# A change to a kernel

A Trainium2 kernel in raw Bass. Each change is traced through the code before it is run; then its result is given, and at the end why.

## The inputs

From the reference program:

~~~python
kernel_name = 'mk_metaformer_d1_conv_nchw768_r4_2f63f2'
_drawn_inputs = setup_inputs
def setup_inputs(seed: int=0):
    np.random.seed(seed)
    _w = jnp.asarray
    def _rec_inputs():
        import jax
        import jax.numpy as jnp
        _gk = jax.random.key(seed)
        x = -0.0002221 + 1 * jax.random.normal(jax.random.fold_in(_gk, 1), (8, 192, 16, 16), jnp.float32)
        return x
    x = _rec_inputs()
    def _L0_conv_setup():
        import jax, jax.numpy as jnp
        import numpy as np
        K = 7
        PAD = K // 2
        EPS = 1e-12
        def _offsets():
            offs = []
            offs += [(i, i) for i in range(K)]
            offs += [(i, K // 2) for i in range(K)]
            offs += [(i, K - 1 - i) for i in range(K)]
            offs += [(K // 2, i) for i in range(K)]
            return offs
        key = jax.random.key(seed)
        k1, k2, k3 = jax.random.split(key, 3)
        B, C, H, W = (8, 192, 16, 16)
        OUT_C = 192
        feature = jax.random.normal(k1, (B, C, H, W), dtype=jnp.float32)
        conv_w = jax.random.normal(k2, (OUT_C, C + 4 * K), dtype=jnp.float32) * 0.02
        conv_b = jax.random.normal(k3, (OUT_C,), dtype=jnp.float32) * 0.02
        return {'feature': feature, 'conv_w': conv_w, 'conv_b': conv_b}
    _L0_conv_all = _L0_conv_setup()
    _L0_conv_in = {k: v for k, v in _L0_conv_all.items() if k in ('conv_w', 'conv_b')}
    del _L0_conv_all
    def _L0_ffn_setup():
        import jax, jax.numpy as jnp
        import numpy as np
        E = 8
        TOP_K = 2
        CAP_RATIO = 1.2
        key = jax.random.key(seed)
        k1, k2, k3, k4 = jax.random.split(key, 4)
        B, L, D, H = (2, 512, 192, 512)
        x = jax.random.normal(k1, (B, L, D), dtype=jnp.float32)
        Wg = jax.random.normal(k2, (D, E), dtype=jnp.float32) * 0.02
        W1 = jax.random.normal(k3, (E, D, 2 * H), dtype=jnp.float32) * 0.02
        W2 = jax.random.normal(k4, (E, H, D), dtype=jnp.float32) * 0.02
        return {'x': x, 'Wg': Wg, 'W1': W1, 'W2': W2}
    _L0_ffn_all = _L0_ffn_setup()
    _L0_ffn_in = {k: v for k, v in _L0_ffn_all.items() if k in ('Wg', 'W1', 'W2')}
    del _L0_ffn_all
    return {'x': x, 'L0_conv_conv_w': _L0_conv_in['conv_w'], 'L0_conv_conv_b': _L0_conv_in['conv_b'], 'L0_ffn_Wg': _L0_ffn_in['Wg'], 'L0_ffn_W1': _L0_ffn_in['W1'], 'L0_ffn_W2': _L0_ffn_in['W2']}
def setup_inputs(seed=0):
    import zlib
    import numpy as np
    out = dict(_drawn_inputs(seed))
    spreads = {}
    factors = {'L0_conv_conv_b': 2.894, 'L0_ffn_Wg': 5.361, 'L0_ffn_W1': 4.639, 'L0_ffn_W2': 4.642}
    for name, (base, spread) in spreads.items():
        noise = np.random.default_rng([zlib.crc32(name.encode()), seed]).standard_normal(out[name].shape)
        drawn = base * np.exp(spread * noise) if base else spread * noise
        out[name] = jnp.asarray(drawn.astype(out[name].dtype))
    for name, factor in factors.items():
        out[name] = (out[name] * factor).astype(out[name].dtype)
    return out
~~~

## The kernel

This version passes the check below. Parts that the changes do not touch are left out, as marked.

~~~python
from contextlib import ExitStack
import numpy as np
import concourse.bass as bass
from concourse import mybir
F32 = mybir.dt.float32
F32R = mybir.dt.float32r
BF16 = mybir.dt.bfloat16
U32 = mybir.dt.uint32
I32 = mybir.dt.int32
ALU = mybir.AluOpType
ACT = mybir.ActivationFunctionType
AX_X = mybir.AxisListType.X
P = 128
IMAGES, C, SIDE = 8, 192, 16
PIXELS = SIDE * SIDE
TOKENS = IMAGES * PIXELS
CB = C - P
TILES = 4
GROUP = TILES * P
GROUPS = TOKENS // GROUP
K = 7
PAD = K // 2
NCORR = 4 * K
REACH = PAD * SIDE + PAD
SPAN = 2 * REACH + 1
SEEN = P + REACH
WIN = P + 2 * REACH
SKEW = WIN + 1
E, TOPK, H = 8, 2, 512
CAP = int(1.2 * TOKENS / E)
CHUNK = CAP + CAP % 2
CHUNKS = [(0, CHUNK), (CHUNK, 2 * CHUNK)]
USED = TOPK * CHUNK
SLOT_TILES = -(-USED // P)
SLOTS = SLOT_TILES * P
FRONT_TILES = -(-CHUNK // P)
ROW_DIFF, ROW_X = 0, 1
ROW_B = ROW_X + P
ROW_B2 = ROW_X + C
ROW = ROW_B2 + CB
NH = H // P
NW = C + 2 * E
TABLE = E * SLOT_TILES
C_IDENT = 0
C_UPPER = C_IDENT + P
C_IOTA = C_UPPER + P
C_MASK = C_IOTA + P
C_TOK = C_MASK + TILES * NCORR
C_SIGN = C_TOK + GROUPS * TILES * TOPK
C_SPARE = C_SIGN + SLOT_TILES
C_LIST = C_SPARE + TABLE
C_ALL = C_LIST + TILES * TOPK
def constants():
    c = np.zeros((P, C_ALL), np.float32)
    p = np.arange(P)
    c[:, C_IDENT:C_IDENT + P] = np.eye(P)
    c[:, C_UPPER:C_UPPER + P] = p[:, None] < p[None, :]
    c[:, C_IOTA:C_IOTA + P] = np.arange(P)
    offsets = [(i, i) for i in range(K)] + [(i, PAD) for i in range(K)]
    offsets += [(i, K - 1 - i) for i in range(K)] + [(PAD, i) for i in range(K)]
    for t in range(TILES):
        pixel = (t * P + p) % PIXELS
        for n, (r, s) in enumerate(offsets):
            y, x = pixel // SIDE + r - PAD, pixel % SIDE + s - PAD
            c[:, C_MASK + t * NCORR + n] = (y >= 0) & (y < SIDE) & (x >= 0) & (x < SIDE)
    for t in range(GROUPS * TILES):
        for k in range(TOPK):
            c[:, C_TOK + t * TOPK + k] = t * P + p + 1
            c[:, C_LIST + t % TILES * TOPK + k] = k * CHUNK
    for t in range(SLOT_TILES):
        c[:, C_SIGN + t] = np.where(t * P + p < CHUNK, -1.0, 1.0)
    for n in range(TABLE):
        c[:, C_SPARE + n] = TOKENS + n % SLOT_TILES * P + p + 1
    return c
class Count:
    def __init__(self, base):
        self.base, self.n = base, 0
    def up(self):
        self.n += 1
        return 1
    @property
    def now(self):
        return self.base + self.n
def metaformer_kernel(nc, x, conv_wt, conv_w, wg, w1, w2, consts, out):
    gram_dram = nc.dram_tensor("gram_dram", [GROUPS, TILES, P * SKEW], F32, kind="Internal").ap()
    rows_dram = nc.dram_tensor("rows_dram", [TOKENS, ROW], F32, kind="Internal").ap()
    with ExitStack() as ctx:
        def sb(name, shape, dt=F32):
            return ctx.enter_context(nc.sbuf_tensor(name, shape, dt))
        def sem(name):
            return ctx.enter_context(nc.semaphore(name))
        bank = [ctx.enter_context(nc.psum_tensor(f"bank{i}", [P, 512], F32)) for i in range(2)]
        low = ctx.enter_context(nc.psum_tensor("low", [P, 1024], F32))
        bank += [low[:, 0:512], low[:, 512:1024]]
        bank.append(ctx.enter_context(nc.psum_tensor("bank4", [P, 512], F32)))
        both = ctx.enter_context(nc.psum_tensor("both", [P, 1024], F32))
        bank += [both[:, 0:512], both[:, 512:1024]]
        bank.append(ctx.enter_context(nc.psum_tensor("bank7", [P, 512], F32)))
        conv_out = [o[:, :].rearrange("p (t n) -> p t n", t=TILES) for o in (both, both, low, both)]
        cst = sb("cst", [P, C_ALL])
        ident = cst[:, C_IDENT:C_IDENT + P]
        iota = cst[:, C_IOTA:C_IOTA + P]
        mask = cst[:, C_MASK:C_TOK].rearrange("p (t n) -> p t n", t=TILES)
        sign = cst[:, C_SIGN:C_SPARE]
        spare = cst[:, C_SPARE:C_LIST]
        list_at = cst[:, C_LIST:C_ALL]
        before = sb("before", [P, P], BF16)
        ones = sb("ones", [P, P], BF16)
        eps_c = sb("eps_c", [P, 1])
        eps_t = sb("eps_t", [P, 1])
        ones_f = sb("ones_f", [P, P])
        conv_a = sb("conv_a", [P, NW])
        conv_b = sb("conv_b", [CB + NCORR + 1, NW])
        back_a = sb("back_a", [P, C + NCORR + 1])
        back_b = sb("back_b", [CB, C + NCORR + 1])
        wg_a = sb("wg_a", [P, E])
        wg_b = sb("wg_b", [CB, E])
        def pair(name, shape, dt=F32):
            return [sb(f"{name}{b}", shape, dt) for b in range(2)]
        NT = GROUPS * TILES
        xt = sb("xt", [P, NT, C])
        f = pair("f", [P, TILES, C])
        fc = pair("fc", [P, TILES, CB + NCORR + 1])
        ct = sb("ct", [CB + NCORR + 1, GROUP])
        gram = pair("gram", [P, TILES, WIN])
        near = pair("near", [P, TILES, SPAN])
        picked = sb("picked", [P, TILES, NCORR])
        stat_a = sb("stat_a", [P, NT, 6])
        mv_a = sb("mv_a", [P, NT, 2])
        stat_b = sb("stat_b", [P, NT, 6])
        mv_b = sb("mv_b", [P, NT, 2])
        sd_a = sb("sd_a", [P, NT])
        len_a = sb("len_a", [P, NT])
        rstd_a = sb("rstd_a", [P, NT])
        len_c = sb("len_c", [P, NT])
        q_a = sb("q_a", [P, NT])
        shift_a = sb("shift_a", [P, NT])
        norm = sb("norm", [P, NT])
        inv_norm = sb("inv_norm", [P, NT])
        sd_b = sb("sd_b", [P, NT])
        rstd_b = sb("rstd_b", [P, NT])
        shift_b = sb("shift_b", [P, NT])
        warm = sb("warm", [P, 1])
        row = [sb(f"row{g}", [P, TILES, ROW_B2]) for g in range(GROUPS)]
        part = sb("part", [P, TILES, E])
        score = sb("score", [P, TILES, E])
        gap = sb("gap", [P, TILES])
        unit = sb("unit", [P, TILES])
        top = sb("top", [P, TILES, 8])
        top_e = sb("top_e", [P, TILES, 8], U32)
        onehot = sb("onehot", [P, TILES, TOPK, E], BF16)
        seen = sb("seen", [P, GROUPS, TOPK * E], BF16)
        chosen = sb("chosen", [P, TOPK * E])
        place_e = sb("place_e", [P, TILES * TOPK, E])
# ... lines 155 to 178 left out
        wt = [sb(f"wt{b}", [P, SLOT_TILES]) for b in range(2)]
        ft_a = [sb(f"ft_a{g}", [P, GROUP])[:, :] for g in range(GROUPS)]
        ft_b = [sb(f"ft_b{g}", [P, GROUP])[:, :] for g in range(2)]
        ft_b.append(rows[0][:, :, :].rearrange("p t r -> p (t r)")[:, 0:GROUP])
# ... lines 183 to 191 left out
        y = sb("y", [P, SLOT_TILES, C])
        x_in = [sem(f"x_in{g}") for g in range(GROUPS)]
        cst_in = sem("cst_in"); conv_in = sem("conv_in"); gate_in = sem("gate_in")
        w_in = [sem(f"w_in{b}") for b in range(2)]
# ... lines 196 to 198 left out
        f_back = sem("f_back"); front_turned = sem("front_turned"); ft_front = sem("ft_front"); tail_front = sem("tail_front")
        fc_copied = sem("fc_copied"); f_turned = sem("f_turned"); ft_ready = sem("ft_ready")
        gram_done = sem("gram_done"); gram_sb = sem("gram_sb")
        gram_out = [[sem(f"gram_out{h}_{b}") for b in range(2)] for h in range(2)]
        near_in = [sem(f"near_in{b}") for b in range(2)]
# ... lines 204 to 216 left out
        y_done = sem("y_done"); y_half = sem("y_half"); y_ready = sem("y_ready"); added = sem("added")
        block = ctx.enter_context(nc.Block(no_gpsimd_drain=True))
        W_LOADS = 16 * 4
        HT = NH * 2
        def pieces(b):
            r2, w2 = raw_2[b][:, :].rearrange("p (k n) -> p k n", k=NH), w_2[b]
            halves = [slice(0, H), slice(H, 2 * H)]
            return ([(raw_b[b][:, h], hi_b[b][:, h], lo_b[b][:, h]) for h in halves]
                    + [(raw_a[b][:, h], hi_a[b][:, h], lo_a[b][:, h]) for h in halves]
                    + [(r2[:, k, :], w2[:, k, 0, :], w2[:, k, 1, :]) for k in (slice(0, NH // 2), slice(NH // 2, NH))])
        TABLE_AT = TILES * TOPK * E
        ROW_STORES = 2 * (GROUPS + 1)
        PIECES, W1_PIECES = 6, 4
        HI_AT = {0: 0, 2: 1, 3: 2, 5: 3, 6: 4}
        LO_AT = {1: 0, 3: 1, 4: 2, 6: 3}
        BLOCKS = [(c, j) for c in range(2) for j in range(NH)]
        REST_B = 2 * P
        def go_cut(go):
            if go == 0:
                return 0, FRONT_TILES, 0, FRONT_TILES * P, bank[7], 0
            return FRONT_TILES, SLOT_TILES, FRONT_TILES * P, USED, bank[6], REST_B
        Y_BANK = [4, 5, 2, 3, 4]
        def load_w1(queue, e, b):
            w1e = w1[bass.ds(e, 1), :, :].rearrange("e k n -> (e k) n")
            queue.dma_start(raw_b[b][0:CB, :], w1e[P:C, :]).then_inc(w_in[b], 16)
            queue.dma_start(raw_b[b][CB:P, :], w1e[P:C, :]).then_inc(w_in[b], 16)
            queue.dma_start(raw_a[b][:, :], w1e[0:P, :]).then_inc(w_in[b], 16)
        def load_w2(queue, e, b):
            w2e = w2[bass.ds(e, 1), :, :].rearrange("e (k p) n -> (e p) k n", p=P)
            queue.dma_start(raw_2[b][:, :].rearrange("p (k n) -> p k n", k=NH), w2e).then_inc(w_in[b], 16)
        def alone(eng):
            eng.sem_inc(passed, 1)
        def experts(eng, run):
            run(0, 0, 0, True, False)
            with eng.Fori(0, (E - 2) // 2) as j:
                run(j * 2 + 1, j, 1, False, False)
                run(j * 2 + 2, j + 1, 0, False, False)
            run(E - 1, (E - 1) // 2, (E - 1) % 2, False, True)
        @block.sync
        def _(sp):
            xv = x.rearrange("(t p) c -> p t c", p=P)
            ov = out[0:TOKENS, :].rearrange("(t p) c -> p t c", p=P)
            def load_x(g):
                tiles = slice(g * TILES, (g + 1) * TILES)
                sp.dma_start(xt[:, tiles, :], xv[:, tiles, :]).then_inc(x_in[g], 16)
            load_x(0)
            sp.dma_start(cst[:, :], consts).then_inc(cst_in, 16)
            load_x(1)
            sp.dma_start(wg_a[:, :], wg[0:P, :]).then_inc(gate_in, 16)
            sp.dma_start(wg_b[:, :], wg[P:, :]).then_inc(gate_in, 16)
            sp.dma_start(back_a[:, :], conv_w[0:P, :]).then_inc(gate_in, 16)
            sp.dma_start(back_b[:, :], conv_w[P:, :]).then_inc(gate_in, 16)
            sp.dma_start(conv_a[:, 0:C], conv_wt[0:P, :]).then_inc(conv_in, 16)
            sp.dma_start(conv_b[:, 0:C], conv_wt[P:, :]).then_inc(conv_in, 16)
            load_x(2)
            load_x(3)
            def gram_round(g):
                b, turn = g % 2, g // 2
                for h in range(2):
                    sp.wait_ge(gram_sb, 2 * g + h + 1)
                    sp.dma_start(gram_dram[g, 2 * h:2 * h + 2, 0:P * WIN].rearrange("t (p w) -> p t w", w=WIN),
                                 gram[b][:, 2 * h:2 * h + 2, :]).then_inc(gram_out[h][b], 16)
                if g >= 2:
                    sp.wait_ge(corr_ready, g - 1)
                for h in range(2):
                    sp.wait_ge(gram_out[h][b], 16 * (turn + 1))
                    sp.dma_start(near[b][:, 2 * h:2 * h + 2, :],
                                 gram_dram[g, 2 * h:2 * h + 2, :].rearrange("t (p s) -> p t s", s=SKEW)[:, :, 0:SPAN]
                                 ).then_inc(near_in[b], 16)
            def store_x1(g):
                sp.wait_ge(x1_ready, g + 1)
                tiles = slice(g * TILES, (g + 1) * TILES)
                sp.dma_start(ov[:, tiles, :], xt[:, tiles, :]).then_inc(x1_out, 16)
            def store_rows(g):
                to = rows_dram[g * GROUP:(g + 1) * GROUP, :].rearrange("(t p) r -> p t r", p=P)
                sp.wait_ge(tn_ready, g + 1)
                for h in range(2) if g + 1 == GROUPS else (1,):
                    t = slice(2 * h, 2 * h + 2) if g + 1 == GROUPS else slice(0, TILES)
                    sp.wait_ge(tn_half, 2 * g + h + 1)
                    sp.dma_start(to[:, t, 0:ROW_B2], row[g][:, t, :]).then_inc(rows_out, 16)
                    sp.dma_start(to[:, t, ROW_B2:], row[g][:, t, ROW_B:]).then_inc(rows_out, 16)
            gram_round(0)
            gram_round(1)
            gram_round(2)
            store_x1(0)
            store_rows(0)
            gram_round(3)
            store_x1(1)
            store_rows(1)
            store_x1(2)
            store_rows(2)
            store_rows(3)
            store_x1(3)
            sp.wait_ge(rows_in[1][1], 16 * (SLOT_TILES - FRONT_TILES))
            def expert(e, half, b, first, last):
                if last or first:
                    return
                sp.wait_ge(w_lo, PIECES * e)
                load_w1(sp, e + 1, 1 - b)
                load_w2(sp, e + 1, 1 - b)
            experts(sp, expert)
            sp.wait_ge(x1_out, 16 * GROUPS)
            sp.wait_ge(added, 16 * SLOT_TILES * E)
        @block.gpsimd
        def _(pool):
            G = nc.gpsimd
            G.memset(eps_c[:, :], 1e-6)
            G.memset(eps_t[:, :], 1e-5)
            G.memset(ones[:, :], 1.0)
            G.memset(ones_f[:, :], 1.0)
            G.memset(seen[:, 0, :], 0.0)
            G.memset(conv_b[:, C + E:], 0.0).then_inc(fills, 1)
            for g in range(GROUPS):
                G.memset(ft_b[g], 0.0).then_inc(blank, 1)
            for b in range(2):
                edges = gram[b][:, :, :].rearrange("p t w -> p (t w)")
                for h in range(2):
                    at = 2 * h * WIN
                    G.memset(edges[:, at:at + REACH], 0.0)
                    G.memset(edges[:, at + REACH + 2 * SEEN:at + 2 * WIN], 0.0).then_inc(blank, 1)
            def copy_f(g):
                pool.wait_ge(f_ready, g + 1)
                if g < 2:
                    pool.wait_ge(f_back, g + 1)
                if g >= 2:
                    pool.wait_ge(c_turned, g - 1)
                G.tensor_copy(fc[g % 2][:, :, 0:CB], f[g % 2][:, :, P:C]).then_inc(fc_copied, 1)
            def masked_inverse(g):
                pool.wait_ge(norm_ready, g + 1)
                if g >= 1:
                    pool.wait_ge(corr_ready, g)
                inv = inv_norm[:, g * TILES:(g + 1) * TILES].unsqueeze(2)
                G.tensor_tensor(picked[:, :, :], mask, inv.broadcast_to([P, TILES, NCORR]),
                                ALU.mult).then_inc(picked_ready, 1)
                if g >= 2:
                    pool.wait_ge(c_turned, g - 1)
                G.tensor_copy(fc[g % 2][:, :, CB + NCORR:], inv)
            def correlations(g):
                b = g % 2
                pool.wait_ge(picked_ready, g + 1)
                pool.wait_ge(near_in[b], 32 * (g // 2 + 1))
                for n, (start, pitch) in enumerate([(0, SIDE + 1), (PAD, SIDE),
                                                    (2 * PAD, SIDE - 1), (PAD * SIDE, 1)]):
                    last = G.tensor_tensor(fc[b][:, :, CB + n * K:CB + (n + 1) * K],
                                           near[b][:, :, start:start + (K - 1) * pitch + 1:pitch],
                                           picked[:, :, n * K:(n + 1) * K], ALU.mult)
                last.then_inc(corr_ready, 1)
# ... lines 364 to 376 left out
            def gather(e):
                b = e % 2
                if e >= 2:
                    pool.wait_ge(rows_turned, 2 * (e - 1))
                    pool.wait_ge(arg_ready, e - 1)
                for t in range(SLOT_TILES):
                    n = e * SLOT_TILES + t
                    G.indirect_dma_start(
                        out=rows[b][:, t, :], out_offset=None, in_=rows_dram,
                        in_offset=bass.IndirectOffsetOnAxis(ap=source[:, n:n + 1], axis=0)).then_inc(rows_in[b][t // FRONT_TILES], 16)
# ... lines 387 to 390 left out
            pool.wait_ge(source_ready, 2)
            pool.wait_ge(x1_out, 16 * GROUPS)
            for e in range(E):
                if e + 2 < E:
# ... lines 395 to 406 left out
        def _(s):
            def tiles(g):
                return slice(g * TILES, (g + 1) * TILES)
            def deviation(g):
                s.wait_ge(var_a, g + 1)
                nc.scalar.activation(sd_a[:, tiles(g)], mv_a[:, tiles(g), 1], ACT.Sqrt, bias=eps_c[:, :])
                nc.scalar.activation(len_a[:, tiles(g)], mv_a[:, tiles(g), 1], ACT.Sqrt,
                                     scale=float(C)).then_inc(sqrt_a, 1)
            def features(g):
                s.wait_ge(q_ready, g + 1)
                if g >= 2:
                    s.wait_ge(f_turned, g - 1)
                    s.wait_ge(fc_copied, g - 1)
                for t in range(2 if g < 2 else TILES):
                    n = g * TILES + t
                    last = nc.scalar.activation(f[g % 2][:, t, :], xt[:, n, :], ACT.Identity,
                                                bias=shift_a[:, n:n + 1], scale=q_a[:, n:n + 1])
                last.then_inc(f_ready, 1)
            def take_features(g):
                if g == 0:
                    s.wait_ge(front_turned, 1)
                    nc.scalar.copy(ft_a[g][:, 0:2 * P], bank[0][:, 0:2 * P]).then_inc(ft_front, 1)
                    s.wait_ge(f_turned, 1)
                    nc.scalar.copy(ft_a[g][:, 2 * P:], bank[5][:, 0:2 * P]).then_inc(ft_ready, 1)
                    return
                s.wait_ge(f_turned, g + 1)
                s.wait_ge(blank, g + 1)
                nc.scalar.copy(ft_a[g], bank[0][:, :])
                nc.scalar.copy(ft_b[g][0:CB, :], bank[1][0:CB, :]).then_inc(ft_ready, 1)
            def take_gram(g, halves=(0, 1)):
                to = gram[g % 2][:, :, :].rearrange("p t w -> p (t w)")
                for h in halves:
                    if g == 0 and h == 0:
                        s.wait_ge(blank, 2 * GROUPS)
                    if g >= 2:
                        s.wait_ge(gram_out[h][g % 2], 16 * (g // 2))
                    s.wait_ge(gram_done, 2 * g + h + 1)
                    at = 2 * h * WIN + REACH
                    nc.scalar.copy(to[:, at:at + 2 * SEEN].rearrange("p (t w) -> p t w", t=2),
                                   bank[2 + h][:, :].rearrange("p (t w) -> p t w", t=2)[:, :, 0:SEEN]).then_inc(gram_sb, 1)
            def take_corr(g):
                s.wait_ge(c_turned, g + 1)
                nc.scalar.copy(ct[:, :], bank[4][0:CB + NCORR + 1, :]).then_inc(ct_ready, 1)
            def deviation_b(g):
                s.wait_ge(var_b, g + 1)
                nc.scalar.activation(sd_b[:, tiles(g)], mv_b[:, tiles(g), 1], ACT.Sqrt,
                                     bias=eps_t[:, :]).then_inc(sqrt_b, 1)
            def normed(g):
                s.wait_ge(shift_ready, g + 1)
                for n in range(g * TILES, (g + 1) * TILES):
                    done = nc.scalar.activation(row[g][:, n - g * TILES, ROW_X:ROW_B2], xt[:, n, :], ACT.Identity,
                                                bias=shift_b[:, n:n + 1], scale=rstd_b[:, n:n + 1])
                    if n % 2:
                        done.then_inc(tn_half, 1)
            def split_hi(half, b, which):
                raw, hi, _ = pieces(b)[which]
                if which == 0:
                    s.wait_ge(w_in[b], W_LOADS * (half + 1))
                nc.scalar.copy(hi, raw).then_inc(w_hi, 1)
            s.wait_ge(fills, 1)
            nc.scalar.activation(warm[:, :], eps_t[:, :], ACT.Sqrt)
            deviation(0)
            features(0)
            take_features(0)
            take_gram(0, (0,))
            deviation(1)
            take_gram(0, (1,))
            features(1)
            take_features(1)
            deviation(2)
            load_w1(s, 0, 0)
            take_gram(1, (0,))
            take_corr(0)
            deviation(3)
            take_gram(1, (1,))
            features(2)
            take_features(2)
            features(3)
            take_gram(2)
            take_corr(1)
            deviation_b(0)
            normed(0)
            load_w2(s, 0, 0)
            take_features(3)
            take_gram(3)
            take_corr(2)
            deviation_b(1)
            normed(1)
            for n in range(PIECES // 2):
                split_hi(0, 0, n)
            take_corr(3)
            load_w1(s, 1, 1)
            deviation_b(2)
            normed(2)
            load_w2(s, 1, 1)
            for n in range(PIECES // 2, PIECES):
                split_hi(0, 0, n)
            deviation_b(3)
            normed(3)
            nc.scalar.activation(warm[:, :], eps_t[:, :], ACT.Silu)
            def slots_hi(e, go):
                s.wait_ge(rows_turned, 2 * e + go + 1)
                tile, _, a, z, bank_b, off_b = go_cut(go)
                at = a - tile * P
                nc.scalar.copy(xh_a[:, a:z], bank[6][:, at:at + z - a]).then_inc(x_hi, 1)
                nc.scalar.copy(x_b[:, a:z], bank_b[:, off_b + at:off_b + at + z - a]).then_inc(x_hi, 1)
            slots_hi(0, 0)
            def expert(e, half, b, first, last):
                def hidden_hi(n):
                    c, j = BLOCKS[n]
                    lo, hi = CHUNKS[c]
                    s.wait_ge(act_ready, HT * e + n + 1)
                    nc.scalar.copy(ah[:, j, lo:hi], act[n % 3][:, 0:hi - lo]).then_inc(a_hi, 1)
                for n, (c, j) in enumerate(BLOCKS):
                    lo, hi = CHUNKS[c]
                    s.wait_ge(h_done, HT * e + n + 1)
                    if n >= 2 or not first:
                        s.wait_ge(act_ready, HT * e + n - 1)
                    nc.scalar.activation(sil[n % 2][:, 0:hi - lo], bank[2 * (n % 2) + 1][:, 0:hi - lo],
                                         ACT.Silu).then_inc(sil_ready, 1)
                    if n >= 1:
                        hidden_hi(n - 1)
                    if first and n == 2:
                        slots_hi(0, 1)
                    if n == 3:
                        s.wait_ge(arg_ready, e + 1)
                        nc.scalar.activation(th[:, :], arg[:, :], ACT.Tanh, scale=0.5).then_inc(th_ready, 1)
                    if n in HI_AT and not last:
                        if n == 0 and not first:
                            s.wait_ge(y_done, SLOT_TILES * e)
                        split_hi(half if b == 0 else half + 1, 1 - b, HI_AT[n])
                hidden_hi(HT - 1)
                def half_y(t):
                    s.wait_ge(y_done, SLOT_TILES * e + t + 1)
                    if t >= 2 or not first:
                        s.wait_ge(y_ready, SLOT_TILES * e + t - 1)
                    m = min(P, USED - t * P)
                    nc.scalar.activation(y_part[t % 2][0:m, :], bank[Y_BANK[t]][0:m, C:2 * C], ACT.Copy,
                                         scale=wt[b][0:m, t:t + 1]).then_inc(y_half, 1)
                s.wait_ge(wt_ready, e + 1)
                if not last:
                    slots_hi(e + 1, 0)
                half_y(0)
                half_y(1)
                if not last:
                    slots_hi(e + 1, 1)
# ... lines 553 to 558 left out
        def _(v):
            V = nc.vector
            step = Count(0)
            def tiles(g):
                return slice(g * TILES, (g + 1) * TILES)
            def then(ins):
                ins.then_inc(v_step, step.up())
                v.wait_ge(v_step, step.now)
            def stats(g):
                v.wait_ge(x_in[g], 16)
                for t in range(g * TILES, (g + 1) * TILES):
                    last = V.bn_stats(stat_a[:, t, :], xt[:, t, :])
                then(last)
                for t in range(g * TILES, (g + 1) * TILES):
                    last = V.bn_aggr(mv_a[:, t, :], stat_a[:, t, :])
                last.then_inc(var_a, 1)
# ... lines 575 to 592 left out
            def take_tail():
                v.wait_ge(blank, 1)
                v.wait_ge(front_turned, 1)
                V.tensor_copy(ft_b[0][0:CB, 0:2 * P], bank[1][0:CB, 0:2 * P]).then_inc(tail_front, 1)
                v.wait_ge(f_turned, 1)
                V.tensor_copy(ft_b[0][0:CB, 2 * P:], bank[6][0:CB, 0:2 * P]).then_inc(tail_ready, 1)
            def center():
                v.wait_ge(fills, 1)
                v.wait_ge(sums_done, 1)
                V.scalar_tensor_tensor(out=conv_a[:, C + E:], in0=bank[4][:, 0:E], scalar=-1.0 / C, in1=wg_a[:, :],
                                       op0=ALU.mult, op1=ALU.add)
                V.scalar_tensor_tensor(out=conv_b[0:CB, C + E:], in0=bank[4][0:CB, 0:E], scalar=-1.0 / C,
                                       in1=wg_b[:, :], op0=ALU.mult, op1=ALU.add).then_inc(centered, 1)
            def take_router():
                v.wait_ge(back_done, 1)
                V.tensor_copy(conv_a[:, C:C + E], bank[4][:, E:2 * E])
                V.tensor_copy(conv_b[:, C:C + E], bank[4][0:CB + NCORR + 1, 2 * E:3 * E]).then_inc(router_ready, 1)
            def combine(g):
                v.wait_ge(conv_done, g + 1)
                then(V.tensor_tensor(part[:, :, :], conv_out[g][:, :, C + E:NW],
                                     sd_a[:, tiles(g)].unsqueeze(2).broadcast_to([P, TILES, E]), ALU.mult))
                then(V.tensor_tensor(score[:, :, :], conv_out[g][:, :, C:C + E], part[:, :, :], ALU.add))
            def residual(g):
                for t in range(TILES):
                    n = g * TILES + t
                    last = V.scalar_tensor_tensor(out=xt[:, n, :], in0=conv_out[g][:, t, 0:C],
                                                  scalar=norm[:, n:n + 1], in1=xt[:, n, :],
                                                  op0=ALU.mult, op1=ALU.add)
                last.then_inc(x1_ready, 1)
            def stats_b(g):
                v.wait_ge(x1_ready, g + 1)
                for n in range(g * TILES, (g + 1) * TILES):
                    last = V.bn_stats(stat_b[:, n, :], xt[:, n, :])
                then(last)
                for n in range(g * TILES, (g + 1) * TILES):
                    last = V.bn_aggr(mv_b[:, n, :], stat_b[:, n, :])
                last.then_inc(var_b, 1)
            def choose(g):
# ... lines 631 to 642 left out
                V.tensor_tensor(gap[:, :], top[:, :, 1], top[:, :, 0], ALU.subtract)
                if g + 1 < GROUPS:
                    v.wait_ge(choice_ready, g + 1)
                    then(V.tensor_reduce(chosen[:, :], onehot[:, :, :, :].rearrange("p t k e -> p (k e) t"),
# ... lines 647 to 661 left out
            def row_scales(g):
                v.wait_ge(sqrt_b, g + 1)
                then(V.reciprocal(rstd_b[:, tiles(g)], sd_b[:, tiles(g)]))
                V.scalar_tensor_tensor(out=shift_b[:, tiles(g)], in0=mv_b[:, tiles(g), 0], scalar=-1.0,
                                       in1=rstd_b[:, tiles(g)], op0=ALU.mult, op1=ALU.mult).then_inc(shift_ready, 1)
                then(V.tensor_tensor(unit[:, :], norm[:, tiles(g)], rstd_b[:, tiles(g)], ALU.mult))
                V.tensor_tensor(row[g][:, :, ROW_DIFF], gap[:, :], unit[:, :], ALU.mult).then_inc(tn_ready, 1)
# ... lines 669 to 682 left out
            def indices():
                used = E * SLOT_TILES
                v.wait_ge(table_done, GROUPS)
                then(V.tensor_reduce(filled[:, :],
                                     bank[7][:, TABLE_AT:TABLE_AT + GROUPS * used].rearrange("p (g n) -> p n g", g=GROUPS),
                                     AX_X, ALU.add))
                V.tensor_scalar(source[:, :], filled[:, :], -1.0, 0.0, ALU.add, ALU.max).then_inc(source_ready, 1)
                then(V.scalar_tensor_tensor(out=vacant[:, :], in0=filled[:, :], scalar=0.0, in1=spare,
                                            op0=ALU.is_equal, op1=ALU.mult))
                V.scalar_tensor_tensor(out=goal[:, :], in0=vacant[:, :], scalar=-1.0, in1=filled[:, :],
                                       op0=ALU.add, op1=ALU.add).then_inc(source_ready, 1)
# ... lines 694 to 705 left out
            V.tensor_copy(before[:, :], cst[:, C_UPPER:C_UPPER + P]).then_inc(before_ready, 1)
            for g in range(GROUPS):
                combine(g)
                choose(g)
                residual(g)
                stats_b(g)
                if g + 1 < GROUPS:
                    find_slots(g)
                    row_scales(g)
# ... lines 715 to 719 left out
            def slots_lo(e, go):
                tile, _, a, z, bank_b, off_b = go_cut(go)
                at = a - tile * P
                v.wait_ge(x_hi, 4 * e + 2 * go + 1 + go)
                V.tensor_tensor(xl_a[:, a:z], bank[6][:, at:at + z - a], xh_a[:, a:z].bitcast(F32),
                                ALU.subtract).then_inc(x_lo, 1)
                v.wait_ge(x_hi, 4 * e + 2 * go + 2)
                V.tensor_tensor(x_b[CB:P, a:z], bank_b[CB:P, off_b + at:off_b + at + z - a], x_b[CB:P, a:z].bitcast(F32),
                                ALU.subtract).then_inc(x_lo, 1)
            def weights_lo(e, b, which):
                raw, hi, lo = pieces(b)[which]
                v.wait_ge(w_hi, PIECES * e + which + 1)
                V.tensor_tensor(lo, raw, hi.bitcast(F32), ALU.subtract).then_inc(w_lo, 1)
# ... lines 733 to 735 left out
            for n in range(W1_PIECES, PIECES):
                weights_lo(0, 0, n)
            def expert(e, half, b, first, last):
                def hidden_lo(n):
                    c, j = BLOCKS[n]
                    lo, hi = CHUNKS[c]
                    v.wait_ge(a_hi, HT * e + n + 1)
                    V.tensor_tensor(al[:, j, lo:hi], act[n % 3][:, 0:hi - lo], ah[:, j, lo:hi].bitcast(F32),
                                    ALU.subtract).then_inc(a_lo, 1)
                for n, (c, j) in enumerate(BLOCKS):
                    lo, hi = CHUNKS[c]
                    if n >= 3 or not first:
                        v.wait_ge(a_lo, HT * e + n - 2)
                    v.wait_ge(sil_ready, HT * e + n + 1)
                    V.tensor_tensor(act[n % 3][:, 0:hi - lo], bank[2 * (n % 2)][:, 0:hi - lo],
                                    sil[n % 2][:, 0:hi - lo], ALU.mult).then_inc(act_ready, 1)
                    if n >= 1:
                        hidden_lo(n - 1)
                    if n in LO_AT and not last:
                        weights_lo(e + 1, 1 - b, LO_AT[n])
                    if first and n == 2:
                        slots_lo(0, 1)
                    if n == 2:
                        V.tensor_tensor(arg[:, :], rows[b][:, :, ROW_DIFF], sign, ALU.mult).then_inc(arg_ready, 1)
                    if n == 5:
                        v.wait_ge(th_ready, e + 1)
                        V.tensor_scalar(wt[b][:, :], th[:, :], 0.5, 0.5, ALU.mult, ALU.add).then_inc(wt_ready, 1)
                hidden_lo(HT - 1)
                v.wait_ge(wt_ready, e + 1)
                def take_y(t):
                    v.wait_ge(y_done, SLOT_TILES * e + t + 1)
                    m = min(P, USED - t * P)
                    v.wait_ge(y_half, SLOT_TILES * e + t + 1)
                    V.scalar_tensor_tensor(out=y[0:m, t, :], in0=bank[Y_BANK[t]][0:m, 0:C],
                                           scalar=wt[b][0:m, t:t + 1], in1=y_part[t % 2][0:m, :],
                                           op0=ALU.mult, op1=ALU.add).then_inc(y_ready, 1)
                if not first:
                    v.wait_ge(added, 16 * SLOT_TILES * e)
                if last:
                    for t in range(SLOT_TILES):
                        take_y(t)
                    return
                slots_lo(e + 1, 0)
                take_y(0)
                take_y(1)
                slots_lo(e + 1, 1)
                for t in range(2, SLOT_TILES):
                    take_y(t)
                weights_lo(e + 1, 1 - b, PIECES - 2)
                weights_lo(e + 1, 1 - b, PIECES - 1)
            experts(v, expert)
        @block.tensor
        def _(pe):
            T = nc.tensor
            BUSY_START, BUSY_END = 20, 24
            def keep_busy(n, idle):
                for _ in range(n):
                    T.matmul(idle[:, :], ones[:, :], ones[:, :].unsqueeze(1).broadcast_to([P, 4, P]),
                             start=True, stop=True)
            def turn_f(g):
                if g >= 1:
                    pe.wait_ge(ft_ready, g)
                if g == 1:
                    pe.wait_ge(tail_ready, 1)
                pe.wait_ge(f_ready, g + 1)
                for t in range(TILES):
                    if t == 2 and g < 2:
                        pe.wait_ge(f_back, g + 1)
                    to_a, to_b, at = (bank[5], bank[6], t - 2) if g == 0 and t >= 2 else (bank[0], bank[1], t)
                    T.transpose(to_a[:, at * P:(at + 1) * P], f[g % 2][:, t, 0:P], ident)
                    last = T.transpose(to_b[0:CB, at * P:(at + 1) * P], f[g % 2][:, t, P:C], ident)
                    if t == 1 and g == 0:
                        last.then_inc(front_turned, 1)
                last.then_inc(f_turned, 1)
            def grams(g):
                if g >= 1:
                    pe.wait_ge(ft_ready, g + 1)
                    pe.wait_ge(gram_sb, 2 * g)
                fa, fb = ft_a[g], ft_b[g]
                for t in range(TILES):
                    if g == 0 and t == 0:
                        pe.wait_ge(ft_front, 1)
                        pe.wait_ge(tail_front, 1)
                    if g == 0 and t == 2:
                        pe.wait_ge(ft_ready, 1)
                        pe.wait_ge(tail_ready, 1)
                    o = bank[2 + t // 2][:, 256 * (t % 2):256 * (t % 2) + SEEN]
                    own = slice(t * P, (t + 1) * P)
                    start = t // 2 * PIXELS + t % 2 * (P - REACH)
                    win = slice(start, start + SEEN)
                    T.matmul(o, fa[:, own], fa[:, win], start=True, stop=False)
                    last = T.matmul(o, fb[:, own], fb[:, win], start=False, stop=True)
                    if t % 2:
                        last.then_inc(gram_done, 1)
            def turn_corr(g):
                if g >= 1:
                    pe.wait_ge(ct_ready, g)
                pe.wait_ge(fc_copied, g + 1)
                pe.wait_ge(corr_ready, g + 1)
                for t in range(TILES):
                    last = T.transpose(bank[4][0:CB + NCORR + 1, t * P:(t + 1) * P], fc[g % 2][:, t, :], ident)
                last.then_inc(c_turned, 1)
            def conv_features(g):
                if g == 0:
                    pe.wait_ge(conv_in, 32)
                    pe.wait_ge(router_ready, 1)
                if g in (1, 3):
                    pe.wait_ge(x1_ready, {1: 1, 3: 2}[g])
                if g == 2:
                    pe.wait_ge(gram_sb, 2 * GROUPS)
                for t in range(TILES):
                    T.matmul(conv_out[g][:, t, 0:NW], ft_a[g][:, t * P:(t + 1) * P], conv_a[:, :],
                             start=(t % 2 == 0), stop=False, skip_group_check=True)
            def conv_rest(g):
                pe.wait_ge(ct_ready, g + 1)
                for t in range(TILES):
                    last = T.matmul(conv_out[g][:, t, 0:NW], ct[:, t * P:(t + 1) * P], conv_b[:, :],
                                    start=False, stop=True, skip_group_check=True)
                last.then_inc(conv_done, 1)
            def router_sums():
                pe.wait_ge(gate_in, 64)
                T.matmul(bank[4][:, 0:E], ones_f[:, :], wg_a[:, :], start=True, stop=False)
                T.matmul(bank[4][:, 0:E], ones_f[0:CB, :], wg_b[:, :], start=False, stop=True).then_inc(sums_done, 1)
            def router_back():
                pe.wait_ge(centered, 1)
                for at, rows_of in ((E, slice(0, P)), (2 * E, slice(P, C + NCORR + 1))):
                    o = bank[4][0:rows_of.stop - rows_of.start, at:at + E]
                    T.matmul(o, back_a[:, rows_of], conv_a[:, C + E:], start=True, stop=False)
                    last = T.matmul(o, back_b[:, rows_of], conv_b[0:CB, C + E:], start=False, stop=True)
                last.then_inc(back_done, 1)
            def places(g):
                if g == 0:
                    pe.wait_ge(before_ready, 1)
                pe.wait_ge(choice_ready, g + 1)
                o = bank[7][:, 0:TILES * TOPK * E]
                picks = onehot[:, :, :, :].rearrange("p t k e -> p (t k e)")
                T.matmul(o, before[:, :], picks, start=True, stop=False)
                for d in range(1, TILES):
                    n = d * TOPK * E
                    T.matmul(o[:, n:], ones[:, :], picks[:, 0:TILES * TOPK * E - n], start=False, stop=False,
                             skip_group_check=True)
                if g >= 1:
                    pe.wait_ge(seen_ready, g)
                    pe.wait_ge(slot_ready, g)
                T.matmul(o, ones[:, :], seen[:, g, :].unsqueeze(1).broadcast_to([P, TILES, TOPK * E]),
                         start=False, stop=True).then_inc(place_done, 1)
            def fill_table(g):
                used = E * SLOT_TILES
                pe.wait_ge(spots_ready, g + 1)
                o = bank[7][:, TABLE_AT + g * used:TABLE_AT + (g + 1) * used]
                for n in range(TILES * TOPK):
                    last = T.matmul(o, lane_e[:, n, :], tile_e[:, n, :, :].rearrange("p e j -> p (e j)"),
                                    start=(n == 0), stop=(n == TILES * TOPK - 1))
                last.then_inc(table_done, 1)
            pe.wait_ge(fills, 1)
            keep_busy(BUSY_START, bank[0])
            pe.wait_ge(cst_in, 16)
            turn_f(0)
            router_sums()
            grams(0)
            router_back()
            turn_f(1)
            conv_features(0)
            grams(1)
            turn_corr(0)
            conv_rest(0)
            turn_f(2)
            places(0)
            grams(2)
            turn_corr(1)
            conv_features(1)
            conv_rest(1)
            turn_f(3)
            grams(3)
            fill_table(0)
            places(1)
            turn_corr(2)
            conv_features(2)
            conv_rest(2)
            conv_features(3)
            turn_corr(3)
            conv_rest(3)
            fill_table(1)
            places(2)
            fill_table(2)
            places(3)
            fill_table(3)
            keep_busy(BUSY_END, bank[0])
            def turn_rows(e, half, b, go):
                start, end, _, _, bank_b, off_b = go_cut(go)
                pe.wait_ge(rows_in[b][go], 16 * (end - start) * (half + 1))
                if go == 1:
                    pe.wait_ge(x_lo, 4 * e + 1)
                for t in range(start, end):
                    at = (t - start) * P
                    T.transpose(bank[6][:, at:at + P], rows[b][:, t, ROW_X:ROW_X + P], ident)
                    last = T.transpose(bank_b[:, off_b + at:off_b + at + P], rows[b][:, t, ROW_B:], ident)
                last.then_inc(rows_turned, 1)
            turn_rows(0, 0, 0, 0)
            def expert(e, half, b, first, last):
                pe.wait_ge(w_lo, PIECES * e + W1_PIECES)
                for n, (c, j) in enumerate(BLOCKS):
                    lo, hi = CHUNKS[c]
                    if first and n == 2:
                        turn_rows(0, 0, 0, 1)
                    if n >= 2 or not first:
                        pe.wait_ge(act_ready, HT * e + n - 1)
                    if n == 1 and not first:
                        pe.wait_ge(y_ready, SLOT_TILES * e - 1)
                    for half_h in range(2):
                        o = bank[2 * (n % 2) + half_h][:, 0:hi - lo]
                        cols = slice((half_h * NH + j) * P, (half_h * NH + j + 1) * P)
                        if j == 0 and half_h == 0:
                            pe.wait_ge(x_hi, 4 * e + 2 * c + 1)
                        T.matmul(o, hi_a[b][:, cols], xh_a[:, lo:hi], start=True, stop=False)
                        T.matmul(o, lo_a[b][:, cols], xh_a[:, lo:hi], start=False, stop=False)
                        if j == 0 and half_h == 0:
                            pe.wait_ge(x_lo, 4 * e + 2 * c + 1)
                        T.matmul(o, hi_a[b][:, cols], xl_a[:, lo:hi], start=False, stop=False)
                        if j == 0 and half_h == 0:
                            pe.wait_ge(x_lo, 4 * e + 2 * c + 2)
                        T.matmul(o, hi_b[b][:, cols], x_b[:, lo:hi], start=False, stop=False)
                        mm = T.matmul(o, lo_b[b][:, cols], x_b[:, lo:hi], start=False, stop=True)
                    mm.then_inc(h_done, 1)
                def out_tile(t):
                    m = min(P, USED - t * P)
                    if t == 0:
                        pe.wait_ge(w_lo, PIECES * (e + 1))
                    pe.wait_ge(a_lo, HT * e + (NH if (t + 1) * P <= CHUNK else HT))
                    if t == 0 and not first:
                        pe.wait_ge(y_ready, SLOT_TILES * e)
                    if t == SLOT_TILES - 1:
                        pe.wait_ge(y_ready, SLOT_TILES * e + 1)
                    acc = bank[Y_BANK[t]][0:m, 0:2 * C]
                    cols = slice(t * P, t * P + m)
                    for j in range(NH):
                        T.matmul(acc, ah[:, j, cols], w_2[b][:, j, :, :].rearrange("p h n -> p (h n)"),
                                 start=(j == 0), stop=(j == NH - 1))
                        mm = T.matmul(acc[:, 0:C], al[:, j, cols], w_2[b][:, j, 0, :],
# ... lines 975 to 986 left out
def kernel(x, L0_conv_conv_w, L0_conv_conv_b, L0_ffn_Wg, L0_ffn_W1, L0_ffn_W2):
# ... lines 988 to 999 left out
    args = [nc.dram_tensor(n, a.shape, mybir.dt.from_np(a.dtype), kind="ExternalInput").ap() for n, a in arrays.items()]
    out = nc.dram_tensor("out", (TOKENS + SLOTS, C), F32, kind="ExternalOutput").ap()
# ... lines 1002 to 1006 left out
~~~

## The check

Each version is built for the chip and then run in the instruction-level simulator with its race detector on. The run must end, and the outputs must be finite and agree with the reference within bounds. A version can fail by a data race, a semaphore race, a deadlock, NaN or inf, wrong values, a read of memory that it has not written, or a refusal by the build. The simulator fills memory that was never written with NaN and refuses most reads of bytes that still belong to an earlier tile.

## Change 1, to the kernel above

~~~diff
--- before.py
+++ after.py
@@ -89,14 +89,15 @@
             return ctx.enter_context(nc.sbuf_tensor(name, shape, dt))
         def sem(name):
             return ctx.enter_context(nc.semaphore(name))
-        bank = [ctx.enter_context(nc.psum_tensor(f"bank{i}", [P, 512], F32)) for i in range(2)]
+        first = ctx.enter_context(nc.psum_tensor("first", [P, 1024], F32))
+        bank = [first[:, 0:512], first[:, 512:1024]]
         low = ctx.enter_context(nc.psum_tensor("low", [P, 1024], F32))
         bank += [low[:, 0:512], low[:, 512:1024]]
         bank.append(ctx.enter_context(nc.psum_tensor("bank4", [P, 512], F32)))
         both = ctx.enter_context(nc.psum_tensor("both", [P, 1024], F32))
         bank += [both[:, 0:512], both[:, 512:1024]]
         bank.append(ctx.enter_context(nc.psum_tensor("bank7", [P, 512], F32)))
-        conv_out = [o[:, :].rearrange("p (t n) -> p t n", t=TILES) for o in (both, both, low, both)]
+        conv_out = [o[:, :].rearrange("p (t n) -> p t n", t=TILES) for o in (both, both, first, both)]
         cst = sb("cst", [P, C_ALL])
         ident = cst[:, C_IDENT:C_IDENT + P]
         iota = cst[:, C_IOTA:C_IOTA + P]
@@ -298,13 +299,13 @@
             gram_round(0)
             gram_round(1)
             gram_round(2)
-            store_x1(0)
             store_rows(0)
             gram_round(3)
+            store_rows(1)
+            store_x1(0)
             store_x1(1)
-            store_rows(1)
+            store_rows(2)
             store_x1(2)
-            store_rows(2)
             store_rows(3)
             store_x1(3)
             sp.wait_ge(rows_in[1][1], 16 * (SLOT_TILES - FRONT_TILES))
@@ -482,22 +483,23 @@
             features(2)
             take_features(2)
             features(3)
-            take_gram(2)
+            take_gram(2, (0,))
+            deviation_b(0)
+            take_gram(2, (1,))
             take_corr(1)
-            deviation_b(0)
             normed(0)
             load_w2(s, 0, 0)
             take_features(3)
             take_gram(3)
+            deviation_b(1)
             take_corr(2)
-            deviation_b(1)
             normed(1)
             for n in range(PIECES // 2):
                 split_hi(0, 0, n)
+            deviation_b(2)
             take_corr(3)
+            normed(2)
             load_w1(s, 1, 1)
-            deviation_b(2)
-            normed(2)
             load_w2(s, 1, 1)
             for n in range(PIECES // 2, PIECES):
                 split_hi(0, 0, n)
@@ -787,7 +789,7 @@
         @block.tensor
         def _(pe):
             T = nc.tensor
-            BUSY_START, BUSY_END = 20, 24
+            BUSY_START, BUSY_FIRST, BUSY_LAST, BUSY_TABLE, BUSY_END = 20, 7, 6, 14, 24
             def keep_busy(n, idle):
                 for _ in range(n):
                     T.matmul(idle[:, :], ones[:, :], ones[:, :].unsqueeze(1).broadcast_to([P, 4, P]),
@@ -842,7 +844,7 @@
                 if g in (1, 3):
                     pe.wait_ge(x1_ready, {1: 1, 3: 2}[g])
                 if g == 2:
-                    pe.wait_ge(gram_sb, 2 * GROUPS)
+                    pe.wait_ge(ft_ready, GROUPS)
                 for t in range(TILES):
                     T.matmul(conv_out[g][:, t, 0:NW], ft_a[g][:, t * P:(t + 1) * P], conv_a[:, :],
                              start=(t % 2 == 0), stop=False, skip_group_check=True)
@@ -897,6 +899,7 @@
             turn_f(1)
             conv_features(0)
             grams(1)
+            keep_busy(BUSY_FIRST, bank[0])
             turn_corr(0)
             conv_rest(0)
             turn_f(2)
@@ -907,18 +910,21 @@
             conv_rest(1)
             turn_f(3)
             grams(3)
-            fill_table(0)
             places(1)
             turn_corr(2)
             conv_features(2)
             conv_rest(2)
+            fill_table(0)
             conv_features(3)
+            fill_table(1)
+            places(2)
+            pe.wait_ge(gram_sb, 2 * GROUPS)
+            keep_busy(BUSY_LAST, bank[2])
             turn_corr(3)
             conv_rest(3)
-            fill_table(1)
-            places(2)
             fill_table(2)
             places(3)
+            keep_busy(BUSY_TABLE, bank[2])
             fill_table(3)
             keep_busy(BUSY_END, bank[0])
             def turn_rows(e, half, b, go):
~~~

### Trace

1. The hunks in order.
   - Banks 0 and 1 become halves of one tensor `first`. `conv_out[2]` moves from `low` (banks 2, 3) to `first` (banks 0, 1).
   - Sync queue: `store_x1(0)` goes behind `gram_round(3)` and `store_rows(1)`. `store_rows(2)` goes ahead of `store_x1(2)`.
   - Scalar queue: `take_gram(2)` is split around `deviation_b(0)`. `deviation_b(1)` and `deviation_b(2)` precede `take_corr(2)` and `take_corr(3)`. `normed(2)` precedes `load_w1(s, 1, 1)`.
   - Busy counts 7, 6 and 14 are added.
   - `conv_features(2)` waits `ft_ready` 4 in place of `gram_sb` 8.
   - `keep_busy(7, bank[0])` follows `grams(1)`.
   - Tensor queue: `fill_table(0)` goes behind `conv_rest(2)`. `fill_table(1)` and `places(2)` go ahead of `turn_corr(3)`. A `gram_sb` 8 wait and two `keep_busy` calls on bank 2 are added.

2. Shapes. `first` is [128, 1024] fp32, 4 KiB or two banks. The view has t=4, n=256; NW = 192+16 = 208, so tiles 0 and 1 lie in bank 0 and tiles 2 and 3 in bank 1. `start=(t % 2 == 0)` opens each bank once, as the bank-wide bit clearing needs. PSUM still totals eight banks. `bank[0]` is now a slice, and `idle[:, :]` indexes it as it would index `low[:, 0:512]`. The outer name `first` is only shadowed by the parameter of `expert`. Legal.

3. Can `conv_features(2)` overwrite banks 0 and 1 under a reader? Their last contents come from `turn_f(3)`, read by `take_features(3)`, whose second copy makes `ft_ready` 4. The new `pe.wait_ge(ft_ready, GROUPS)` is exactly 4. The same count covers the write of `ft_a[2]`. Closed.

4. Who overwrites banks 0 and 1 after `combine(2)` and `residual(2)` read them? The next writer is `keep_busy(BUSY_END, bank[0])`, behind `places(3)`, which waits `choice_ready` 4. The choice of group 3 comes from scores that `combine(3)` writes. Vector reaches that only after `stats_b(2)` has waited `x1_ready` 3, raised by the last instruction of `residual(2)`. The reads are over, so the removal from `low` is sound at this end too.

5. `keep_busy(7, bank[0])`: bank 0 holds `turn_f(1)`. `grams(1)` has already waited `ft_ready` 2, after the scalar copy out of bank 0. `turn_f(2)` overwrites bank 0 later on the same queue. `ones` was filled before `fills`. No reader is disturbed.

6. `keep_busy(6, bank[2])`: bank 2 holds `grams(3)`, read by `take_gram(3)`. The preceding wait is `gram_sb` 8 = 2*4. Nobody reads bank 2 afterwards until block n=1 of the experts rewrites it with `start=True`. The 14-matmul call is covered by the same fact.

7. Does the scalar reordering form a cycle? `deviation_b(0)` needs `var_b` 1, from `combine(0)`, `residual(0)` and `stats_b(0)`. Those need `conv_done` 1, which needs `ct_ready` 1, from `take_corr(0)` earlier. `deviation_b(1)` needs `conv_done` 2, hence `take_corr(1)`, also earlier. `deviation_b(2)` needs `conv_done` 3, hence `take_corr(2)`, again earlier; vector must also pass `row_scales(1)`, which needs `sqrt_b` 2 from `deviation_b(1)`. `normed(2)` needs `row_scales(2)` behind `find_slots(2)`, and `places(2)` is ahead of `turn_corr(3)`. No printed wait closes a cycle.

8. Sync queue: `store_rows(0)` waits `tn_ready` 1 and `tn_half` 2. `normed(0)` precedes `take_gram(3)` on the scalar queue and needs nothing of `gram_round(3)`. `store_rows(1)` needs `normed(1)`, behind `take_corr(2)`, which uses `gram_round(2)`. `x1_out` is waited for only at its full 64 in the printed lines, so order among the stores does not matter. Closed.

9. Bank 7. SLOT_TILES is 5, so `places(g)` writes columns 0:64 and `fill_table(g)` writes 64+40g up to 104+40g, all in one 2 KiB bank. Before the change the printed waits alternate strictly: `places(0)`, then `fill_table(0)` behind `spots_ready` 1, then `places(1)` behind `slot_ready` 1, then `fill_table(1)` behind `spots_ready` 2. No table write followed `places(g)` before spots of group g existed, which need the read of group g.
   After the change: `places(1)` raises `place_done` 2, allowing vector's slot finding for group 1 to read columns 0:64. Tensor goes on with `turn_corr(2)`, `conv_features(2)`, `conv_rest(2)`, then `fill_table(0)`, which waits only `spots_ready` 1, met by group 0. Can it write columns 64:104 while vector reads 0:64 in all four quadrants?

10. Search for an ordering edge. `turn_corr(2)` waits `ct_ready` 2, `fc_copied` 3, `corr_ready` 3. `conv_features(2)` waits `ft_ready` 4. `conv_rest(2)` waits `ct_ready` 3, whose scalar predecessor `deviation_b(1)` needs `var_b` 2. Vector raises that in `stats_b(1)`, just before `find_slots(1)`. So the latest vector event known to tensor precedes the bank 7 read; at that moment vector is heading into the read and tensor into `fill_table(0)`. The Trainium skill's PSUM page says disjoint columns are no protection: a TensorE write and a VectorE access in one bank and quadrant at once raise a collision.

11. The other direction: vector could hold its read until `table_done` 1. `find_slots` and `spots` are left out, so such a wait is not visible. A wait guarding reuse of `lane_e` and `tile_e` need only precede their rewrite, not the bank 7 read. The kernel elsewhere separates accesses by bank: `slots_lo` with go=1 waits for both scalar copies, `x_hi` 4e+4, though its first subtraction needs only the first copy, because both lie in bank 6.

12. Remaining table moves. `fill_table(1)` waits `spots_ready` 2, after the group 1 read; `places(2)` also waits `slot_ready` 2. `fill_table(2)` waits `spots_ready` 3 and `places(3)` waits `slot_ready` 3. Accumulation is unharmed: each group in bank 7 finishes before the next `start=True`, which clears bits and not data. Groups left open in banks 5 and 6 by `conv_features(3)` are untouched by writes to banks 7, 2 and 4.

13. Weighing. The bank moves, busy matmuls and queue moves close on printed waits. The one open place is `fill_table(0)` against vector's read of `places(1)` in bank 7: no printed edge orders them, and only an unseen `table_done` wait before that read would. The forecast is a PSUM bank conflict reported as a data race.

Verdict before the run: it fails with a data race (chance of passing: 36 in 100).

### Result

The version failed with a data race.

~~~text
PsumBankConflict: PSUM bank conflict (core 0): PE WRITE(bank7) and the earlier DVE READ(bank7) both use PSUM bank 7, partitions 0-31, and nothing orders them: the earlier instruction is DVE instruction #134 and engine PE is only synchronized with DVE instructions through #133.
Prior Instruction I-1298 : DVE TensorTensor wait:S[place_done]>=2 out=[dt.float32@place_e_set:[[64, 128], [1, 64]]] in=[dt.float32@bank7_set:[[512, 128], [1, 64]], dt.bfloat16@onehot_set:[[64, 128], [1, 64]]] op=AluOpType.mult  update:S[v_step]++1
Current Instruction I-2084 :  PE Matmult wait:S[spots_ready]>=1 out=[dt.float32@bank7_set+64:[[512, 128], [1, 40]]] in=[dt.float32r@tile_e_set:[[320, 128], [1, 40]], dt.float32r@lane_e_set:[[1024, 128], [1, 128]]] start_tensor_calc=True stop_tensor_calc=False tile_size=(128, 128) tile_position=(0, 0) 
~~~

## Trying a fix

Steps 9 and 10 found this: DVE #134 (I-1298, `place_done` 2) reads bank 7 columns 0:64, while I-2084, the matmul of `fill_table(0)` at column 64, waits only `spots_ready` 1. PE knows DVE through #133. The moved `fill_table(0)` must precede `places(1)` again.

~~~diff
--- before.py
+++ after.py
@@ -911,9 +911,9 @@
             turn_f(3)
             grams(3)
+            fill_table(0)
             places(1)
             turn_corr(2)
             conv_features(2)
             conv_rest(2)
-            fill_table(0)
             conv_features(3)
             fill_table(1)
~~~

Queue order puts the table write of group 0 before `place_done` 2, so the group 1 read comes after it. The later pairs alternate through `spots_ready` and `slot_ready`. A new `slot_ready` 2 wait could deadlock if its increment likely stood behind `table_done` 1; the restored order avoids that. All other moves stay. The remaining risk is a second fault among them or in left-out lines, and the printed waits speak against one. Chance of passing: 88 in 100.

The patched version passed the check.

The run confirms that the restored order ends the race; it was not run on a chip. The patch cures the fault and gives up one part of the change, the later `fill_table(0)`. "must precede `places(1)` again" is too strong: a wait that covers the group 1 read, before the moved call, would also order it. That `slot_ready` 2 might deadlock there was a guess at left-out lines, and no run tested it.

## Why change 1 failed

The deciding rule is from the PSUM page of the Trainium skill: accesses by two engines must be kept apart by bank and quadrant, not by address. Before the change, queue order protected these lines: the table matmuls of group 0 came ahead of `places(1)`, and matmuls complete in program order. On a chip an actual overlap would raise `PSUM_COLLISION` and can return wrong data to the reader; how often they overlap was not run.

The trace in hindsight. The forecast before the first run was right, by the real cause. Steps 9 and 10 decided it: `spots_ready` 1 is stale, and the last known vector event is `stats_b(1)`.

Step 9 is false in "`places(1)` behind `slot_ready` 1": its four opening matmuls wait only for `choice_ready` 2, and only the closing one follows `seen_ready` 1 and `slot_ready` 1. Step 12 treats `places(2)` and `places(3)` the same way; there too the slot waits guard only the last matmul. In the patched version the `spots_ready` wait of the `fill_table` call ahead of each of these calls stands before the opening matmuls too.

The vector read lay in left-out `find_slots`, so steps 9 to 11 inferred it. The message settles that no `table_done` wait orders it.

To carry over. When a matmul group moves past another that shares its PSUM bank, check that a wait or queue order puts every access of the other engine to that bank and quadrant before or after it, even at disjoint columns; a count earned by the previous group orders nothing about the current one.
